# A change to a kernel

A Trainium2 kernel in raw Bass. Each change is traced through the code before it is run; then its result is given, and at the end why.

## The inputs

From the reference program:

~~~python
kernel_name = 'mk_gnn_resnorm_d2_gnn_r8_1b3ecb'
~~~

The reference program's inputs, by name, type and shape:

~~~text
x: float32 [6250, 256]
src: int32 [200000]
dst: int32 [200000]
edge_weight: float32 [200000]
node_vec: float32 [6250]
L0_gnn_gat_w: float32 [256, 256]
L0_gnn_gat_a_src: float32 [4, 64]
L0_gnn_gat_a_tgt: float32 [4, 64]
L0_gnn_gat_b: float32 [256]
L0_gnn_ln_local_g: float32 [256]
L0_gnn_ln_local_b: float32 [256]
L0_gnn_ln_global_g: float32 [256]
L0_gnn_ln_global_b: float32 [256]
L0_gnn_ln2_g: float32 [256]
L0_gnn_ln2_b: float32 [256]
L0_gnn_in_proj_w: float32 [512, 256]
L0_gnn_conv_w: float32 [256, 4]
L0_gnn_conv_b: float32 [256]
L0_gnn_x_proj_w: float32 [48, 256]
L0_gnn_dt_proj_w: float32 [256, 16]
L0_gnn_dt_proj_b: float32 [256]
L0_gnn_A_log: float32 [256, 16]
L0_gnn_D_param: float32 [256]
L0_gnn_out_proj_w: float32 [256, 256]
L0_gnn_wl: float32 [256, 256]
L0_gnn_wg: float32 [256, 256]
L0_gnn_ff1_w: float32 [512, 256]
L0_gnn_ff1_b: float32 [512]
L0_gnn_ff2_w: float32 [256, 512]
L0_gnn_ff2_b: float32 [256]
L1_gnn_W: float32 [256, 256]
L1_gnn_b: float32 [256]
L1_gnn_gamma: float32 [256]
L1_gnn_beta: float32 [256]
~~~

## The kernel

This version passes the check below. Parts that the changes do not touch are left out, as marked.

~~~python
from contextlib import ExitStack
import concourse.bass as bass
from concourse import mybir
F32 = mybir.dt.float32
BF16 = mybir.dt.bfloat16
I32 = mybir.dt.int32
ALU = mybir.AluOpType
ACT = mybir.ActivationFunctionType
AX = mybir.AxisListType
N, E, D = 6250, 200000, 256
HEADS, HD = 4, 64
TP = 125
TILES = N // TP
KB = 8
EDGES_SB = KB * TP
NSB = E // EDGES_SB
W = 48
NA = N + W + 6
ROW = D + HEADS
DSTATE, DCONV, DTR = 16, 4, 16
CH = 500
CT = CH // TP
NCH = -(-N // CH)
NP = NCH * CH
HI, LO = 98, 64
NHIST = HI * LO
SPLITS = 3
EPS = 1e-5
NEG = -3.0e38
class Link:
    def __init__(self, eng, sem):
        self.eng, self.sem, self.n = eng, sem, 0
# ... lines 33 to 36 left out
    def restart(self):
        self.eng.sem_clear(self.sem)
        self.n = 0
# ... lines 40 to 42 left out
    def sb(self, name, shape, dt=F32):
        return self.stack.enter_context(self.nc.sbuf_tensor(self.prefix + name, shape, dt))
    def ps(self, name, shape, dt=F32):
        return self.stack.enter_context(self.nc.psum_tensor(self.prefix + name, shape, dt))
    def sem(self, name):
        self.sems.append(self.nc.alloc_semaphore(self.prefix + name))
        return self.sems[-1]
# ... lines 50 to 52 left out
def rsqrt(v, link, out, value, half, square):
    MAGIC, STEPS = float(0x5F3759DF), 3
    link(v.tensor_scalar(out.bitcast(I32), value.bitcast(I32), 1, None, ALU.logical_shift_right))
    v.tensor_scalar(half, value, -0.5, None, ALU.mult)
    link(v.tensor_scalar(out.bitcast(I32), out.bitcast(I32), -1.0, MAGIC, ALU.mult, ALU.add))
    for _ in range(STEPS):
        link(v.tensor_tensor(square, out, out, ALU.mult))
        link(v.tensor_tensor(square, square, half, ALU.mult))
        link(v.scalar_tensor_tensor(out, square, 1.5, out, ALU.add, ALU.mult))
def tables_block(nc, A, S, K):
    G = 5
    GN = G * TP
    HC = 16
    HSTEPS = E // TP // HC
    with ExitStack() as stack:
        M = Parts(nc, stack, "tab_")
# ... lines 69 to 95 left out
        const_in, weights_in, dst_in, src_in = (M.sem(n) for n in ("const_in", "weights_in", "dst_in", "src_in"))
# ... lines 97 to 104 left out
        link_v, pad_ready, pad_out = M.sem("link_v"), M.sem("pad_ready"), M.sem("pad_out")
# ... lines 106 to 121 left out
                def step(i, last):
                    for par in range(2):
                        sp.wait_ge(proj_copied, i * (2 * G) + (par + 1) * G)
                        sp.dma_start(rows_dram[bass.ds(i * 2 + par, 1)].rearrange("a p j c -> (a p) j c"),
                                     rows[:, par, :, 0:ROW]).then_inc(rows_out[par], 16)
                        sp.wait_ge(rows_maxed, i * 2 + par + 1)
                        sp.dma_start(scores_dram[bass.ds(i * 2 + par, 1)].rearrange("a p j c -> (a p) j c"),
                                     split[:, par].rearrange("p j s h -> p j (s h)")).then_inc(scores_out[par], 16)
                        if not last:
                            sp.dma_start(xt[:, par], xT[:, :, bass.ds((i * 2 + par + 2) * GN, GN)]).then_inc(xt_in[par], 16)
# ... lines 132 to 163 left out
                def step(i, first):
                    for par in range(2):
                        pe.wait_ge(xt_in[par], (i + 1) * 16)
                        for j in range(G):
                            if not (first and par == 0):
                                pe.wait_ge(proj_copied, i * (2 * G) + (par - 1) * G + j + 1)
                            for k in range(2):
                                last = nc.tensor.matmul(psr[j][:, :], xt[:, par, k, j * TP:(j + 1) * TP], waug[:, k],
                                                        start=(k == 0), stop=(k == 1))
                            last.then_inc(proj_done, 1)
# ... lines 174 to 194 left out
                def step(i, first):
                    for par in range(2):
                        if not first:
                            act.wait_ge(rows_out[par], i * 16)
                            act.wait_ge(scores_out[par], i * 16)
                            act.wait_ge(rows_maxed, i * 2 + par - 1)
                        for j in range(G):
                            act.wait_ge(proj_done, i * (2 * G) + par * G + j + 1)
                            act.copy(rows[:, par, j], psr[j][:, :]).then_inc(proj_copied, 1)
# ... lines 204 to 261 left out
def ranks_block(nc, A, S, K):
    PADT = (NP - N) // TP
    with ExitStack() as stack:
        M = Parts(nc, stack, "rank_")
# ... lines 266 to 268 left out
        x_in, z_ready, z_out, rank_ready, scattered, link_v = (
            M.sem(n) for n in ("x_in", "z_ready", "z_out", "rank_ready", "scattered", "link_v"))
# ... lines 271 to 292 left out
def mamba_block(nc, A, S, K):
    ODD = [1.0 / 13, 1.0 / 11, 1.0 / 9, 1.0 / 7, 1.0 / 5, 1.0 / 3]
    with ExitStack() as stack:
        M = Parts(nc, stack, "mam_")
# ... lines 297 to 319 left out
        pos = M.sb("pos", [128, 2, CH])
# ... lines 321 to 335 left out
        params_in, x_in, x_turned, xT_ready = (M.sem(n) for n in ("params_in", "x_in", "x_turned", "xT_ready"))
# ... lines 337 to 342 left out
        y_ready, out_done, out_copied, stored = (M.sem(n) for n in ("y_ready", "out_done", "out_copied", "stored"))
        a_ready, history, init_ready, link_v, link_a = (M.sem(n) for n in ("a_ready", "history", "init_ready", "link_v", "link_a"))
        with nc.Block() as block:
            @block.sync
            def _(sp):
# ... lines 348 to 353 left out
                ys = S.ys.rearrange("(c j p) f -> c p j f", j=CT, p=TP)
                sp.dma_start(xr[:, :, :], xs[0]).then_inc(x_in, 16)
                def step(c, last):
                    if not last:
                        sp.wait_ge(x_turned, c + 1)
                        sp.dma_start(xr[:, :, :], xs[bass.ds(c + 1, 1)].rearrange("a p j f -> (a p) j f")).then_inc(x_in, 16)
                    sp.wait_ge(out_copied, (c + 1) * CT)
                    sp.dma_start(ys[bass.ds(c, 1)].rearrange("a p j f -> (a p) j f"), yrows[:, :, :]).then_inc(stored, 16)
# ... lines 362 to 534 left out
def edge_pass(nc, A, S, K, weighted):
# ... lines 536 to 543 left out
    with ExitStack() as stack:
        M = Parts(nc, stack, "gat_" if weighted else "gcn_")
# ... lines 546 to 554 left out
        psT = [M.ps(f"psT{i}", [128, 512]) for i in range(2)]
        if weighted:
# ... lines 557 to 568 left out
            emax = M.sb("emax", [TP, KB, HEADS])
# ... lines 570 to 589 left out
        link_v, ticks, credited = M.sem("link_v"), M.sem("ticks"), M.sem("credited")
        key_parts_in, key_ready, key_out, keys_in, col_done, col_copied = (
            M.sem(n) for n in ("key_parts_in", "key_ready", "key_out", "keys_in", "col_done", "col_copied"))
        rows_used = weighed if weighted else summed
        def in_rounds(eng, before, step, after):
            turns = eng.value_load(K.rounds[0:1, 0:1], min_val=1, max_val=-(-N // W))
# ... lines 596 to 607 left out
        def hold(eng, sem, value):
            eng.wait_ge(sem, value)
            eng.sem_inc(ticks, 1)
        with nc.Block() as block:
            @block.sync
            def _(sp):
                if weighted:
                    sp.dma_start(degrow[:, :], S.deg[0:N].rearrange("(t p) -> t p", p=TP)).then_inc(key_parts_in, 16)
                    sp.dma_start(noise[:, :], A.node_vec.rearrange("(t p) -> t p", p=TP)).then_inc(key_parts_in, 16)
                    sp.dma_start(tri[:, :], A.tri).then_inc(key_parts_in, 16)
# ... lines 618 to 625 left out
                def step(m, q, u):
                    s = q * 4 + u
                    n = m * 4 + u
                    hold(sp, summed, DONE(n - 4))
                    sp.dma_start(src[:, u], A.src_cols[bass.ds(s, 1)].rearrange("a p k -> (a p) k")).then_inc(src_in[u], 16)
                    sp.dma_start(dst[:, u], A.dst_cols[bass.ds(s, 1)].rearrange("a p k -> (a p) k")).then_inc(dst_in[u], 16)
                    if weighted:
                        hold(sp, b_done, DONE(n - 2))
                        at = sp.value_load(base_i[0:1, bass.ds(s, 1)], min_val=0, max_val=N)
                        sp.dma_start(dstrow[:, u % 2], A.dst[bass.ds(s * EDGES_SB, EDGES_SB)].partition_broadcast(W)
                                     ).then_inc(dstrow_in[u % 2], 16)
                        sp.dma_start(tscore[:, u % 2], S.stgt[bass.ds(at, W), :]).then_inc(tscore_in[u % 2], 16)
                in_rounds(sp, before, step, nothing)
                if weighted:
                    sp.wait_ge(emax_ready, 1)
                    sp.dma_start(S.emax.rearrange("(p a) -> p a", a=1), emax1[:, :]).then_inc(emax_out, 16)
                    sp.wait_ge(emax_out, 16)
                    sp.dma_start(emaxall[:, :], S.emax.partition_broadcast(TP)).then_inc(emax_in, 16)
            @block.gpsimd
            def _(pool):
                pool.wait_ge(credited, 1)
                def step(m, q, u):
                    s = q * 4 + u
                    hold(pool, src_in[u], (m + 1) * 16)
                    hold(pool, rows_used, DONE(m * 4 + u - 4))
                    for k in range(KB):
                        pool.indirect_dma_start(rows[:, u, k, :], None, table,
                                                bass.IndirectOffsetOnAxis(ap=src[:, u, k:k + 1], axis=0)).then_inc(rows_in[u], 16)
                in_rounds(pool, nothing, step, nothing)
            @block.tensor
            def _(pe):
                if weighted:
                    pe.wait_ge(key_ready, 1)
                    nc.tensor.transpose(psT[0][0:TP, 0:TILES], keyrow[:, :],
                                        K.ident[0:TILES, 0:TILES]).then_inc(col_done, 1)
# ... lines 661 to 699 left out
            def _(act):
                if weighted:
                    act.wait_ge(col_done, 1)
                    act.copy(keycol[:, :], psT[0][0:TP, 0:TILES]).then_inc(col_copied, 1)
                act.wait_ge(credited, 1)
                def copy_sums(n, u):
                    act.wait_ge(summed, DONE(n))
                    act.wait_ge(turned, DONE(n - 2))
                    act.copy(part[:, u % 2], psA[u % 2][:, 0:cols]).then_inc(copied, 1)
                def step(m, q, u):
                    n = m * 4 + u
                    if weighted:
                        act.wait_ge(scored, DONE(n))
                        act.wait_ge(summed, DONE(n - 2))
                        act.activation(wrows[:, u % 2, :, D:ROW], expo[:, u % 2], ACT.Exp).then_inc(w_ready, 1)
                    if not (isinstance(q, int) and q == 0 and u == 0):
                        copy_sums(n - 1, (u - 1) % 4)
# ... lines 717 to 720 left out
            def _(v):
# ... lines 722 to 767 left out
                def scores(m, s, u):
# ... lines 769 to 779 left out
                    v.tensor_tensor(expo[:, u % 2], score[:, :, :], bound[:, :, :], ALU.subtract).then_inc(scored, 1)
                    link(v.tensor_tensor(masked[:, :, :], score[:, :, :], outside[:, u].unsqueeze(2).to_broadcast([TP, KB, HEADS]), ALU.add))
                    link(v.tensor_tensor(emax[:, :, :], emax[:, :, :], masked[:, :, :], ALU.max))
                def window(s):
                    return v.value_load(base_i[0:1, bass.ds(s, 1)], min_val=0, max_val=N)
                def add_sums(m, u, at):
                    n = m * 4 + u
                    hold(v, turned, DONE(n))
                    there = K.sums[:, :, bass.ds(at, W)]
                    if weighted:
                        v.tensor_tensor(K.den[:, bass.ds(at, W)], K.den[:, bass.ds(at, W)], psT[u % 2][0:HEADS + 1, 2 * W:3 * W], ALU.add)
                    v.tensor_tensor(there, there, psT[u % 2][:, 0:2 * W].rearrange("p (k w) -> p k w", k=2), ALU.add).then_inc(added, 1)
                    hold(v, added, DONE(n))
                def weigh(m, s, u):
                    v.wait_ge(w_ready, DONE(m * 4 + u))
                    v.tensor_tensor(wrows[:, u % 2, :, 0:D].rearrange("p k (h f) -> p k h f", h=HEADS),
                                    rows[:, u, :, 0:D].rearrange("p k (h f) -> p k h f", h=HEADS),
                                    wrows[:, u % 2, :, D:ROW].unsqueeze(3).to_broadcast([TP, KB, HEADS, HD]), ALU.mult).then_inc(weighed, 1)
                def before(r):
                    link.restart()
                    select(r * QUADS, 0, 0)
                    select(r * QUADS, 1, 1)
                    if weighted:
                        hold(v, keys_in, (r + 1) * 16)
                def step(m, q, u):
                    s = q * 4 + u
                    known = isinstance(s, int)
                    if u == 0:
                        link.restart()
                    if weighted:
                        scores(m, s, u)
                    if not (known and s >= NSB - 2):
                        select(m + (u + 2) // 4, s + 2, (u + 2) % 4)
                    if weighted:
                        weigh(m, s, u)
                    at = None if known and s == 0 else window(s - 1)
                    if weighted:
                        rank_piece(q, u)
                    if at is not None:
                        add_sums(m - (1 if u == 0 else 0), (u - 1) % 4, at)
                    if known and s == NSB - 1:
                        add_sums(m, u, window(s))
                def after(r):
                    link.restart()
                    link(v.tensor_scalar(base[:, :], base[:, :], float(W), float(N), ALU.add, ALU.min))
                    v.tensor_copy(base_i[:, :], base[0:1, :]).then_inc(base_ready, 1)
                in_rounds(v, before, step, after)
                if weighted:
                    link.restart()
                    v.tensor_reduce(emax1[:, :], emax[:, :, :], axis=AX.XY, op=ALU.max).then_inc(emax_ready, 1)
                    v.wait_ge(emax_in, 16)
                    link(v.tensor_reduce(K.emax[:, :], emaxall[:, :], axis=AX.X, op=ALU.max))
        M.close()
def nodes_block(nc, A, S, K):
# ... lines 834 to 839 stand in the diff
        ff1 = M.sb("ff1", [128, 2, 2 * D])
# ... lines 841 to 867 stand in the diff
        var, rstd, half, square = (M.sb(n, [TP, G]) for n in ("var", "rstd", "half", "square"))
        psR = M.ps("psR", [TP, G, 512])
        psT = M.ps("psT", [128, 2, 512])
# ... lines 871 to 892 stand in the diff
                for t, a in ((wgate[:, 0:2], A.wlT), (wgate[:, 2:4], A.wgT), (ff1[:, :, :], A.ff1_wT), (ff2[:, :, :], A.ff2_wT)):
# ... lines 894 to 997 stand in the diff
                v.wait_ge(weights_in, 96)
                def vec(n):
                    return vecs[:, n].unsqueeze(1).to_broadcast([TP, G, D])
                def layer_norm(out, t, gain=None, shift=None, signal=None):
                    for j in range(G):
                        last = v.bn_stats(stats[:, j], t[:, j])
                    link(last)
                    for j in range(G):
                        last = v.bn_aggr(mv[:, j], stats[:, j])
                    link(last)
                    link(v.tensor_scalar(var[:, :], mv[:, :, 1], EPS, None, ALU.add))
                    rsqrt(v, link, rstd[:, :], var[:, :], half[:, :], square[:, :])
                    for j in range(G):
# ... lines 1011 to 1063 stand in the diff
    CHUNKS = N // CN
    with ExitStack() as stack:
        M = Parts(nc, stack, "out_")
        w = M.sb("w", [128, 2, D])
        vec = M.sb("vec", [128, 3, 2])
        dinv = M.sb("dinv", [128, N])
        g = M.sb("g", [128, 2, CN])
        o = M.sb("o", [128, 2, N])
        stats = M.sb("stats", [128, 2, CHUNKS, 6])
        mv = M.sb("mv", [128, 2, 2])
        gain = M.sb("gain", [128, 2])
        shift = M.sb("shift", [128, 2])
        act_o = M.sb("act_o", [128, 2, CN])
        x1 = M.sb("x1", [TP, 2, D])
        res = M.sb("res", [TP, 2, D])
        stat1 = M.sb("stat1", [TP, 2, 6])
        mv1 = M.sb("mv1", [TP, 2, 2])
        y = M.sb("y", [TP, 2, D])
        var, half, square = (M.sb(n, [128, 2]) for n in ("var", "half", "square"))
        rstd = M.sb("rstd", [TP, 2])
        psO = M.ps("psO", [128, 2, 512])
        psT = M.ps("psT", [TP, 2, 512])
        weights_in, dinv_in, g_ready, o_done, scaled, o_ready = (M.sem(n) for n in ("weights_in", "dinv_in", "g_ready", "o_done", "scaled", "o_ready"))
        norm_ready, relu_ready, turned, x1_in, y_ready, stored = (M.sem(n) for n in ("norm_ready", "relu_ready", "turned", "x1_in", "y_ready", "stored"))
        stat_ready, link_v, link_a, ticks = (M.sem(n) for n in ("stat_ready", "link_v", "link_a", "ticks"))
        def hold(eng, sem, value):
            eng.wait_ge(sem, value)
            eng.sem_inc(ticks, 1)
        def chunks(eng, step):
            step(0, True)
            with eng.Fori(1, CHUNKS) as c:
                step(c, False)
        def by_chunk(dram, c):
            return dram.rearrange("(g j p) c -> g p j c", j=2, p=TP)[bass.ds(c, 1)].rearrange("a p j c -> (a p) j c")
        with nc.Block() as block:
            @block.sync
            def _(sp):
                sp.dma_start(w[:, :, :], A.gcn_w.rearrange("(k p) n -> p k n", p=128)).then_inc(weights_in, 16)
                sp.dma_start(vec[:, :, :], A.colvecs).then_inc(weights_in, 16)
                sp.dma_start(dinv[:, :], S.dinv.partition_broadcast(128)).then_inc(dinv_in, 16)
                def step(c, first):
                    if not first:
                        hold(sp, y_ready, c)
                    sp.dma_start(x1[:, :, :], by_chunk(S.x1, c)).then_inc(x1_in, 16)
                    hold(sp, y_ready, c + 1)
                    sp.dma_start(by_chunk(out, c), y[:, :, :]).then_inc(stored, 16)
                chunks(sp, step)
                sp.wait_ge(stored, 16 * CHUNKS)
            @block.tensor
            def _(pe):
                pe.wait_ge(weights_in, 32)
                def product(c, first):
                    if not first:
# ... lines 1117 to 1122 left out
                def turn(c, first):
                    hold(pe, relu_ready, c + 1)
                    if not first:
                        hold(pe, y_ready, c)
                    for j in range(2):
                        for k in range(2):
                            last = nc.tensor.transpose(psT[:, j, k * 128:(k + 1) * 128], act_o[:, k, j * TP:(j + 1) * TP], K.ident[:, :])
                    last.then_inc(turned, 1)
# ... lines 1131 to 1133 left out
            def _(act):
                def bias(c, first):
# ... lines 1136 to 1139 left out
                def relu(c, first):
# ... lines 1141 to 1144 left out
                    last.then_inc(relu_ready, 1)
                act.wait_ge(weights_in, 32)
# ... lines 1147 to 1150 left out
            def _(v):
                link = Link(v, link_v)
                v.wait_ge(dinv_in, 16)
                def scale(c, first):
                    v.wait_ge(o_done, c + 1)
                    v.tensor_tensor(o[:, :, bass.ds(c * CN, CN)], psO[:, :, 0:CN],
                                    dinv[:, bass.ds(c * CN, CN)].unsqueeze(1).to_broadcast([128, 2, CN]), ALU.mult).then_inc(scaled, 1)
# ... lines 1158 to 1170 left out
                v.tensor_tensor(shift[:, :], vec[:, 2], shift[:, :], ALU.subtract).then_inc(norm_ready, 1)
                link.restart()
                def last_norm(c, first):
# ... lines 1174 to 1185 left out
                    if not first:
                        v.wait_ge(stored, c * 16)
# ... lines 1188 to 1192 left out
def build(nc, A, out):
    S, K = Named(), Named()
    S.proj = nc.dram_tensor("proj_rows", (N, ROW), F32).ap()
    S.stgt = nc.dram_tensor("target_scores", (NA, SPLITS * HEADS), BF16).ap()
    S.smax = nc.dram_tensor("source_maxima", (TP * HEADS,), F32).ap()
    S.low = nc.dram_tensor("window_lows", (NSB,), F32).ap()
    S.span = nc.dram_tensor("superblock_widths", (NSB,), F32).ap()
    S.deg = nc.dram_tensor("out_degrees", (NHIST,), F32).ap()
    S.key = nc.dram_tensor("keys", (N,), F32).ap()
    S.rank = nc.dram_tensor("ranks", (N,), I32).ap()
    S.xs = nc.dram_tensor("ordered_rows", (NP, D), F32).ap()
    S.ys = nc.dram_tensor("mamba_rows", (NP, D), F32).ap()
    S.x1 = nc.dram_tensor("x1_rows", (N, D), F32).ap()
    S.x1d = nc.dram_tensor("x1_scaled_rows", (N, D), F32).ap()
    S.dinv = nc.dram_tensor("degree_scales", (N,), F32).ap()
    S.emax = nc.dram_tensor("score_maxima", (TP,), F32).ap()
    with ExitStack() as stack:
        P = Parts(nc, stack, "")
        K.ident = P.sb("ident", [128, 128])
        K.iota = P.sb("iota", [128, 128])
        K.pidx = P.sb("pidx", [128, 1])
        K.steps = P.sb("steps", [1, 132])
        K.low = P.sb("low", [128, NSB])
        K.smax = P.sb("smax", [TP, HEADS])
        K.rounds = P.sb("rounds", [1, 1], I32)
        K.rank = P.sb("rank", [TP, TILES], I32)
        K.smaller = P.sb("smaller", [TP, 4 * TILES])
        K.ties = P.sb("ties", [TP, TILES])
        K.sums = P.sb("sums", [128, 2, NA])
        K.den = P.sb("den", [HEADS + 1, NA])
        K.emax = P.sb("emax", [TP, 1])
# ... lines 1224 to 1232 left out
def layout(inputs):
# ... lines 1234 to 1241 left out
    halves = lambda a: np.ascontiguousarray(a.reshape(2, 128, -1).transpose(1, 0, 2))
# ... lines 1243 to 1273 left out
~~~

## The check

Each version is built for the chip and then run in the instruction-level simulator with its race detector on. The run must end, and the outputs must be finite and agree with the reference within bounds. A version can fail by a data race, a semaphore race, a deadlock, NaN or inf, wrong values, a read of memory that it has not written, or a refusal by the build. The simulator fills memory that was never written with NaN and refuses most reads of bytes that still belong to an earlier tile. The race detector takes semaphore waits and drains, with what follows from them, as order. Queue order serves between TensorE's matmuls and transposes, except in the row-tile case below; on another engine it does not order a compute instruction's write after an earlier compute instruction's read, whatever the distance. It also counts as data races, when nothing orders them, two engines on one PSUM bank and 32-partition quadrant, reads included; two matmuls from different row tiles of one tiling mode into one bank and quadrant; and two Pool instructions in which different Q7 cores both read or both write the same 16 partitions, the cores being counted from each operand's start partition. A wait on an engine's compute instruction covers its earlier compute instructions. Most reads of SBUF or PSUM bytes last written under another tensor's name are refused, padding included.

## Change 1, to the kernel above

~~~diff
--- before.py
+++ after.py
@@ -834,6 +834,9 @@
     G = 2
     GN = G * TP
     GROUPS = N // GN
+    ENTER, MIX, FEED, LEAVE = range(4)
+    TURNS = GROUPS + LEAVE
+    assert TURNS % 4 == 0
     with ExitStack() as stack:
         M = Parts(nc, stack, "node_")
         wgate = M.sb("wgate", [128, 4, D])
@@ -841,27 +844,27 @@
         ff2 = M.sb("ff2", [128, 4, D])
         ff1_b = M.sb("ff1_b", [128, 4])
         vecs = M.sb("vecs", [TP, 8, D])
-        x = M.sb("x", [TP, G, D])
-        ym = M.sb("ym", [TP, G, D])
-        tsc = M.sb("tsc", [TP, G, SPLITS, HEADS], BF16)
-        rank = M.sb("rank", [TP, G], I32)
+        x = M.sb("x", [TP, 4, G, D])
+        ym = M.sb("ym", [TP, 2, G, D])
+        tsc = M.sb("tsc", [TP, 2, G, SPLITS, HEADS], BF16)
+        rank = M.sb("rank", [TP, 2, G], I32)
         sumsT = M.sb("sumsT", [128, 2, GN])
         denT = M.sb("denT", [HEADS + 1, GN])
         eps_e = M.sb("eps_e", [TP, G, HEADS])
         den = M.sb("den", [TP, G, HEADS])
-        count = M.sb("count", [TP, G])
-        dinv = M.sb("dinv", [TP, G])
+        dinv = M.sb("dinv", [TP, 4, G])
         pre = M.sb("pre", [TP, G, D])
         low = M.sb("low", [TP, G, D])
         pos = M.sb("pos", [TP, G, D])
-        hl = M.sb("hl", [TP, G, D])
-        ha = M.sb("ha", [TP, G, D])
+        hl = M.sb("hl", [TP, 2, G, D])
+        ha = M.sb("ha", [TP, 2, G, D])
         gate = M.sb("gate", [TP, G, D])
-        h = M.sb("h", [TP, G, D])
+        h = M.sb("h", [TP, 2, G, D])
         f = M.sb("f", [TP, G, D])
-        x1 = M.sb("x1", [TP, G, D])
-        x1d = M.sb("x1d", [TP, G, D])
-        hT = M.sb("hT", [128, 4, GN])
+        x1 = M.sb("x1", [TP, 2, G, D])
+        x1d = M.sb("x1d", [TP, 2, G, D])
+        gT = M.sb("gT", [128, 4, GN])
+        hT = M.sb("hT", [128, 2, GN])
         rT = M.sb("rT", [128, 4, GN])
         stats = M.sb("stats", [TP, G, 6])
         mv = M.sb("mv", [TP, G, 2])
@@ -871,22 +874,36 @@
         psG = M.ps("psG", [TP, G, 512])
         psF = M.ps("psF", [128, 2, 512])
         GAT_B, LL_G, LL_B, LG_G, LG_B, L2_G, L2_B, FF2_B = range(8)
-        weights_in, x_in, rank_ready, ym_in = (M.sem(n) for n in ("weights_in", "x_in", "rank_ready", "ym_in"))
-        slices_ready, rows_turned, bound_ready, eps_ready = (M.sem(n) for n in ("slices_ready", "rows_turned", "bound_ready", "eps_ready"))
-        pre_ready, elu_ready, normed, hT_done, hT_ready = (M.sem(n) for n in ("pre_ready", "elu_ready", "normed", "hT_done", "hT_ready"))
+        weights_in, rank_ready = (M.sem(n) for n in ("weights_in", "rank_ready"))
+        stored = [M.sem(f"stored{i}") for i in range(2)]
+        x_in = [M.sem(f"x_in{i}") for i in range(4)]
+        tsc_in = [M.sem(f"tsc_in{i}") for i in range(2)]
+        ym_in = [M.sem(f"ym_in{i}") for i in range(2)]
+        slices_ready, rows_turned, bound_ready, eps_ready, rows_used = (
+            M.sem(n) for n in ("slices_ready", "rows_turned", "bound_ready", "eps_ready", "rows_used"))
+        pre_ready, elu_ready, normed, g_turned, g_copied = (M.sem(n) for n in ("pre_ready", "elu_ready", "normed", "g_turned", "g_copied"))
         gate_done, gate_ready, h_ready, h_turned, h_copied = (M.sem(n) for n in ("gate_done", "gate_ready", "h_ready", "h_turned", "h_copied"))
-        ff1_done, relu_ready, ff2_done, x1_ready, x1_turned, x1_copied = (M.sem(n) for n in (
-            "ff1_done", "relu_ready", "ff2_done", "x1_ready", "x1_turned", "x1_copied"))
-        stored, link_v, link_a, ticks, sums_taken = (M.sem(n) for n in ("stored", "link_v", "link_a", "ticks", "sums_taken"))
+        ff1_done, relu_ready, ff2_done, ff2_used, x1_ready, x1_turned, x1_copied = (M.sem(n) for n in (
+            "ff1_done", "relu_ready", "ff2_done", "ff2_used", "x1_ready", "x1_turned", "x1_copied"))
+        link_v, link_a, ticks = (M.sem(n) for n in ("link_v", "link_a", "ticks"))
         def hold(eng, sem, value):
             eng.wait_ge(sem, value)
             eng.sem_inc(ticks, 1)
-        def groups(eng, step):
-            step(0, True)
-            with eng.Fori(1, GROUPS) as g:
-                step(g, False)
-        def by_group(dram):
-            return dram.rearrange("(g j p) c -> g p j c", j=G, p=TP)
+        def turns(eng, turn):
+            def run(i, u):
+                known = isinstance(i, int)
+                turn(i, u, lambda lag: not known or 0 <= i - lag < GROUPS)
+            for u in range(4):
+                run(u, u)
+            with eng.Fori(1, TURNS // 4 - 1) as q:
+                for u in range(4):
+                    run(q * 4 + u, u)
+            for u in range(4):
+                run(TURNS - 4 + u, u)
+        def by_group(dram, g):
+            return dram.rearrange("(g j p) c -> g p j c", j=G, p=TP)[bass.ds(g, 1)].rearrange("a p j c -> (a p) j c")
+        def later(i, n):
+            return not isinstance(i, int) or i >= n
         with nc.Block() as block:
             @block.sync
             def _(sp):
@@ -894,104 +911,151 @@
                     sp.dma_start(t, a.rearrange("(k p) n -> p k n", p=128)).then_inc(weights_in, 16)
                 sp.dma_start(ff1_b[:, :], A.ff1_b).then_inc(weights_in, 16)
                 sp.dma_start(vecs[:, :, :], A.rowvecs.partition_broadcast(TP)).then_inc(weights_in, 16)
-                def step(g, first):
-                    if not first:
-                        hold(sp, x1_ready, g)
-                    sp.dma_start(x[:, :, :], by_group(A.x)[bass.ds(g, 1)].rearrange("a p j c -> (a p) j c")).then_inc(x_in, 16)
-                    sp.dma_start(tsc[:, :, :, :].rearrange("p j s h -> p j (s h)"), by_group(S.stgt[0:N])[bass.ds(g, 1)].rearrange("a p j c -> (a p) j c")).then_inc(x_in, 16)
-                    hold(sp, x1_ready, g + 1)
-                    sp.dma_start(by_group(S.x1)[bass.ds(g, 1)].rearrange("a p j c -> (a p) j c"), x1[:, :, :]).then_inc(stored, 16)
-                    sp.dma_start(by_group(S.x1d)[bass.ds(g, 1)].rearrange("a p j c -> (a p) j c"), x1d[:, :, :]).then_inc(stored, 16)
-                    with nc.allow_non_contiguous_dma(reason="one value a node"):
-                        sp.dma_start(by_group(S.dinv.rearrange("(n c) -> n c", c=1))[bass.ds(g, 1)].rearrange("a p j c -> (a p) j c"),
-                                     dinv[:, :].unsqueeze(2)).then_inc(stored, 16)
-                groups(sp, step)
-                sp.wait_ge(stored, 48 * GROUPS)
+                def load(g, u):
+                    sp.dma_start(x[:, u], by_group(A.x, g)).then_inc(x_in[u], 16)
+                    sp.dma_start(tsc[:, u % 2].rearrange("p j s h -> p j (s h)"), by_group(S.stgt[0:N], g)).then_inc(tsc_in[u % 2], 16)
+                load(0, 0)
+                def turn(i, u, on):
+                    if on(ENTER) and not (isinstance(i, int) and i + 1 >= GROUPS):
+                        if later(i, 1):
+                            hold(sp, bound_ready, i)
+                        if later(i, 3):
+                            hold(sp, x1_ready, i - 2)
+                        load(i + 1, (u + 1) % 4)
+                    if on(FEED):
+                        g = i - FEED
+                        hold(sp, x1_ready, g + 1)
+                        sp.dma_start(by_group(S.x1, g), x1[:, u % 2]).then_inc(stored[(u - FEED) % 2], 16)
+                        sp.dma_start(by_group(S.x1d, g), x1d[:, u % 2]).then_inc(stored[(u - FEED) % 2], 16)
+                        with nc.allow_non_contiguous_dma(reason="one value a node"):
+                            sp.dma_start(by_group(S.dinv.rearrange("(n c) -> n c", c=1), g),
+                                         dinv[:, (u - FEED) % 4].unsqueeze(2)).then_inc(stored[(u - FEED) % 2], 16)
+                turns(sp, turn)
+                sp.wait_ge(stored[0], 48 * ((GROUPS + 1) // 2))
+                sp.wait_ge(stored[1], 48 * (GROUPS // 2))
             @block.gpsimd
             def _(pool):
-                def step(g, first):
-                    if not first:
-                        hold(pool, x1_ready, g)
-                    pool.tensor_copy(rank[:, :], K.rank[:, bass.ds(g * G, G)]).then_inc(rank_ready, 1)
-                    hold(pool, rank_ready, g + 1)
-                    for j in range(G):
-                        pool.indirect_dma_start(ym[:, j, :], None, S.ys, bass.IndirectOffsetOnAxis(ap=rank[:, j:j + 1], axis=0)).then_inc(ym_in, 16)
-                groups(pool, step)
+                def turn(i, u, on):
+                    if on(ENTER):
+                        if later(i, 2):
+                            hold(pool, rows_used, i - 1)
+                        pool.tensor_copy(rank[:, u % 2], K.rank[:, bass.ds(i * G, G)]).then_inc(rank_ready, 1)
+                        hold(pool, rank_ready, i + 1)
+                        for j in range(G):
+                            pool.indirect_dma_start(ym[:, u % 2, j, :], None, S.ys,
+                                                    bass.IndirectOffsetOnAxis(ap=rank[:, u % 2, j:j + 1], axis=0)).then_inc(ym_in[u % 2], 16)
+                turns(pool, turn)
             @block.tensor
             def _(pe):
                 pe.wait_ge(weights_in, 96)
-                def step(g, first):
-                    hold(pe, slices_ready, g + 1)
-                    if not first:
-                        pe.wait_ge(x1_copied, g)
-                    for j in range(G):
-                        for half in range(2):
-                            nc.tensor.transpose(psR[:, j, half * 128:(half + 1) * 128], sumsT[:, half, j * TP:(j + 1) * TP], K.ident[:, :])
-                        last = nc.tensor.transpose(psR[:, j, D:D + HEADS + 1], denT[:, j * TP:(j + 1) * TP], K.ident[0:HEADS + 1, 0:HEADS + 1])
-                    last.then_inc(rows_turned, 1)
-                    hold(pe, normed, g + 1)
-                    for j in range(G):
-                        for k in range(4):
-                            row = (hl, ha)[k // 2][:, j, (k % 2) * 128:(k % 2 + 1) * 128]
-                            last = nc.tensor.transpose(psT[:, k // 2, (k % 2) * GN + j * TP:(k % 2) * GN + (j + 1) * TP], row, K.ident[0:TP, 0:TP])
-                    last.then_inc(hT_done, 1)
-                    hold(pe, hT_ready, g + 1)
-                    for j in range(G):
-                        for k in range(4):
-                            last = nc.tensor.matmul(psG[:, j, 0:D], hT[:, k, j * TP:(j + 1) * TP], wgate[:, k], start=(k == 0), stop=(k == 3))
-                    last.then_inc(gate_done, 1)
-                    hold(pe, h_ready, g + 1)
-                    for j in range(G):
-                        for k in range(2):
-                            last = nc.tensor.transpose(psT[:, 0, k * GN + j * TP:k * GN + (j + 1) * TP], h[:, j, k * 128:(k + 1) * 128], K.ident[0:TP, 0:TP])
-                    last.then_inc(h_turned, 1)
-                    hold(pe, h_copied, g + 1)
-                    for m in range(4):
-                        for k in range(2):
-                            last = nc.tensor.matmul(psF[:, m // 2, (m % 2) * GN:(m % 2 + 1) * GN], ff1[:, k, m * 128:(m + 1) * 128], hT[:, k],
-                                                    start=(k == 0), stop=(k == 1))
-                    last.then_inc(ff1_done, 1)
-                    hold(pe, relu_ready, g + 1)
-                    for j in range(G):
-                        for k in range(4):
-                            last = nc.tensor.matmul(psG[:, j, 0:D], rT[:, k, j * TP:(j + 1) * TP], ff2[:, k], start=(k == 0), stop=(k == 3))
-                    last.then_inc(ff2_done, 1)
-                    hold(pe, x1_ready, g + 1)
-                    for j in range(G):
-                        for k in range(2):
-                            last = nc.tensor.transpose(psT[:, 0, k * GN + j * TP:k * GN + (j + 1) * TP], x1d[:, j, k * 128:(k + 1) * 128], K.ident[0:TP, 0:TP])
-                    last.then_inc(x1_turned, 1)
-                groups(pe, step)
+                small = K.ident[0:TP, 0:TP]
+                def turn(i, u, on):
+                    if on(ENTER):
+                        hold(pe, slices_ready, i + 1)
+                        if later(i, 1):
+                            hold(pe, rows_used, i)
+                        for j in range(G):
+                            for k in range(2):
+                                nc.tensor.transpose(psR[:, j, k * 128:(k + 1) * 128], sumsT[:, k, j * TP:(j + 1) * TP], K.ident[:, :])
+                            last = nc.tensor.transpose(psR[:, j, D:D + HEADS + 1], denT[:, j * TP:(j + 1) * TP], K.ident[0:HEADS + 1, 0:HEADS + 1])
+                        last.then_inc(rows_turned, 1)
+                    if on(MIX):
+                        s = (u - MIX) % 2
+                        hold(pe, normed, i - MIX + 1)
+                        if later(i, LEAVE + 1):
+                            hold(pe, x1_copied, i - LEAVE)
+                        for j in range(G):
+                            for k in range(4):
+                                row = (hl, ha)[k // 2][:, s, j, (k % 2) * 128:(k % 2 + 1) * 128]
+                                last = nc.tensor.transpose(psT[:, k // 2, (k % 2) * GN + j * TP:(k % 2) * GN + (j + 1) * TP], row, small)
+                        last.then_inc(g_turned, 1)
+                        hold(pe, g_copied, i - MIX + 1)
+                        if later(i, FEED + 1):
+                            hold(pe, ff2_used, i - FEED)
+                        for j in range(G):
+                            for k in range(4):
+                                last = nc.tensor.matmul(psG[:, j, 0:D], gT[:, k, j * TP:(j + 1) * TP], wgate[:, k], start=(k == 0), stop=(k == 3))
+                        last.then_inc(gate_done, 1)
+                    if on(FEED):
+                        g = i - FEED
+                        s = (u - FEED) % 2
+                        hold(pe, h_ready, g + 1)
+                        for j in range(G):
+                            for k in range(2):
+                                last = nc.tensor.transpose(psT[:, 0, k * GN + j * TP:k * GN + (j + 1) * TP], h[:, s, j, k * 128:(k + 1) * 128], small)
+                        last.then_inc(h_turned, 1)
+                        hold(pe, h_copied, g + 1)
+                        for m in range(4):
+                            for k in range(2):
+                                last = nc.tensor.matmul(psF[:, m // 2, (m % 2) * GN:(m % 2 + 1) * GN], ff1[:, k, m * 128:(m + 1) * 128], hT[:, k],
+                                                        start=(k == 0), stop=(k == 1))
+                        last.then_inc(ff1_done, 1)
+                        hold(pe, relu_ready, g + 1)
+                        if on(MIX):
+                            hold(pe, gate_ready, i - MIX + 1)
+                        for j in range(G):
+                            for k in range(4):
+                                last = nc.tensor.matmul(psG[:, j, 0:D], rT[:, k, j * TP:(j + 1) * TP], ff2[:, k], start=(k == 0), stop=(k == 3))
+                        last.then_inc(ff2_done, 1)
+                    if on(LEAVE):
+                        g = i - LEAVE
+                        s = (u - LEAVE) % 2
+                        hold(pe, x1_ready, g + 1)
+                        if on(FEED):
+                            hold(pe, h_copied, i - FEED + 1)
+                        for j in range(G):
+                            for k in range(2):
+                                last = nc.tensor.transpose(psT[:, 1, k * GN + j * TP:k * GN + (j + 1) * TP], x1d[:, s, j, k * 128:(k + 1) * 128], small)
+                        last.then_inc(x1_turned, 1)
+                turns(pe, turn)
             @block.scalar
             def _(act):
                 link = Link(act, link_a)
                 halves = lambda t: t.rearrange("p (k n) -> p k n", k=2)
                 act.wait_ge(weights_in, 96)
-                def step(g, first):
-                    link.restart()
+                def slices(g, first):
+                    if not first:
+                        hold(act, rows_turned, g)
                     act.copy(sumsT[:, :, :], K.sums[:, :, bass.ds(g * GN, GN)])
                     act.copy(denT[:, :], K.den[:, bass.ds(g * GN, GN)]).then_inc(slices_ready, 1)
-                    act.wait_ge(bound_ready, g + 1)
-                    act.activation(eps_e[:, :, :], den[:, :, :], ACT.Exp, scale=-1.0, bias=K.emax[:, 0:1]).then_inc(eps_ready, 1)
-                    act.wait_ge(pre_ready, g + 1)
-                    act.activation(pos[:, :, :], pre[:, :, :], ACT.Relu)
-                    act.activation(low[:, :, :], low[:, :, :], ACT.Exp).then_inc(elu_ready, 1)
-                    act.wait_ge(hT_done, g + 1)
-                    for kk in range(2):
-                        last = act.copy(hT[:, 2 * kk:2 * kk + 2], halves(psT[:, kk, 0:2 * GN]))
-                    last.then_inc(hT_ready, 1)
-                    act.wait_ge(gate_done, g + 1)
-                    link(act.activation(gate[:, :, :], psG[:, :, 0:D], ACT.Exp, scale=-1.0))
-                    act.activation(gate[:, :, :], gate[:, :, :], ACT.Copy, bias=1.0).then_inc(gate_ready, 1)
-                    act.wait_ge(h_turned, g + 1)
-                    act.copy(hT[:, 0:2], halves(psT[:, 0, 0:2 * GN])).then_inc(h_copied, 1)
-                    act.wait_ge(ff1_done, g + 1)
-                    for m in range(4):
-                        last = act.activation(rT[:, m], psF[:, m // 2, (m % 2) * GN:(m % 2 + 1) * GN], ACT.Relu, bias=ff1_b[:, m:m + 1])
-                    last.then_inc(relu_ready, 1)
-                    hold(act, x1_turned, g + 1)
-                    act.copy(K.sums[:, :, bass.ds(g * GN, GN)], halves(psT[:, 0, 0:2 * GN])).then_inc(x1_copied, 1)
-                groups(act, step)
+                slices(0, True)
+                def turn(i, u, on):
+                    if u == 0:
+                        link.restart()
+                    if on(MIX):
+                        g = i - MIX
+                        act.wait_ge(g_turned, g + 1)
+                        for k in range(2):
+                            last = act.copy(gT[:, 2 * k:2 * k + 2], halves(psT[:, k, 0:2 * GN]))
+                        last.then_inc(g_copied, 1)
+                    if on(ENTER):
+                        act.wait_ge(bound_ready, i + 1)
+                        act.activation(eps_e[:, :, :], den[:, :, :], ACT.Exp, scale=-1.0, bias=K.emax[:, 0:1]).then_inc(eps_ready, 1)
+                        if not (isinstance(i, int) and i + 1 >= GROUPS):
+                            slices(i + 1, False)
+                    if on(MIX):
+                        g = i - MIX
+                        act.wait_ge(gate_done, g + 1)
+                        if later(i, 2):
+                            act.wait_ge(h_ready, g)
+                        act.activation(gate[:, :, :], psG[:, :, 0:D], ACT.Tanh, scale=0.5).then_inc(gate_ready, 1)
+                    if on(ENTER):
+                        act.wait_ge(pre_ready, i + 1)
+                        act.activation(pos[:, :, :], pre[:, :, :], ACT.Relu)
+                        act.activation(low[:, :, :], low[:, :, :], ACT.Exp).then_inc(elu_ready, 1)
+                    if on(FEED):
+                        g = i - FEED
+                        act.wait_ge(h_turned, g + 1)
+                        act.copy(hT[:, :, :], halves(psT[:, 0, 0:2 * GN])).then_inc(h_copied, 1)
+                        act.wait_ge(ff1_done, g + 1)
+                        for m in range(4):
+                            last = act.activation(rT[:, m], psF[:, m // 2, (m % 2) * GN:(m % 2 + 1) * GN], ACT.Relu, bias=ff1_b[:, m:m + 1])
+                        last.then_inc(relu_ready, 1)
+                    if on(LEAVE):
+                        g = i - LEAVE
+                        hold(act, x1_turned, g + 1)
+                        act.copy(K.sums[:, :, bass.ds(g * GN, GN)], halves(psT[:, 1, 0:2 * GN])).then_inc(x1_copied, 1)
+                turns(act, turn)
             @block.vector
             def _(v):
                 link = Link(v, link_v)
@@ -1011,53 +1075,70 @@
                         last = v.tensor_scalar(out[:, j], t[:, j], mv[:, j, 0:1], rstd[:, j:j + 1], ALU.subtract, ALU.mult)
                     link(last)
                     if gain is not None:
-                        link(v.tensor_tensor(out[:, :, :], out[:, :, :], vec(gain), ALU.mult))
-                        last = v.tensor_tensor(out[:, :, :], out[:, :, :], vec(shift), ALU.add)
+                        link(v.tensor_tensor(out, out, vec(gain), ALU.mult))
+                        last = v.tensor_tensor(out, out, vec(shift), ALU.add)
                         last.then_inc(signal, 1) if signal is not None else link(last)
-                def step(g, first):
-                    link.restart()
-                    v.wait_ge(x_in, (g + 1) * 32)
-                    link(v.tensor_reduce(den[:, :, :], tsc[:, :, :, :].rearrange("p j s h -> p j h s"), axis=AX.X, op=ALU.add))
-                    link(v.tensor_tensor(den[:, :, :], den[:, :, :], K.smax[:, :].unsqueeze(1).to_broadcast([TP, G, HEADS]), ALU.add))
-                    v.scalar_tensor_tensor(den[:, :, :], den[:, :, :], 0.2, den[:, :, :], ALU.mult, ALU.max).then_inc(bound_ready, 1)
-                    v.wait_ge(ym_in, (g + 1) * 16 * G)
-                    link(v.tensor_tensor(ha[:, :, :], x[:, :, :], ym[:, :, :], ALU.add))
-                    layer_norm(ha, ha, LG_G, LG_B)
-                    v.wait_ge(rows_turned, g + 1)
-                    v.wait_ge(eps_ready, g + 1)
-                    if not first:
-                        v.wait_ge(stored, g * 48)
-                    link(v.scalar_tensor_tensor(den[:, :, :], eps_e[:, :, :], 1e-16, psR[:, :, D:D + HEADS], ALU.mult, ALU.add))
-                    link(v.tensor_scalar(var[:, :], psR[:, :, D + HEADS], 1.0, None, ALU.add))
-                    rsqrt(v, link, dinv[:, :], var[:, :], half[:, :], square[:, :])
-                    link(v.tensor_scalar(den[:, :, :], den[:, :, :], 1e-37, None, ALU.max))
-                    link(v.reciprocal(den[:, :, :], den[:, :, :]))
-                    link(v.tensor_tensor(pre[:, :, :].rearrange("p j (h f) -> p j h f", h=HEADS),
-                                         psR[:, :, 0:D].rearrange("p j (h f) -> p j h f", h=HEADS),
-                                         den[:, :, :].unsqueeze(3).to_broadcast([TP, G, HEADS, HD]), ALU.mult))
-                    link(v.tensor_tensor(pre[:, :, :], pre[:, :, :], x[:, :, :], ALU.add))
-                    link(v.tensor_tensor(pre[:, :, :], pre[:, :, :], vec(GAT_B), ALU.add))
-                    v.tensor_scalar(low[:, :, :], pre[:, :, :], 0.0, None, ALU.min).then_inc(pre_ready, 1)
-                    v.wait_ge(elu_ready, g + 1)
-                    link(v.scalar_tensor_tensor(hl[:, :, :], low[:, :, :], -1.0, pos[:, :, :], ALU.add, ALU.add))
-                    layer_norm(hl, hl, LL_G, LL_B, normed)
-                    v.wait_ge(normed, g + 1)
-                    link(v.tensor_tensor(h[:, :, :], hl[:, :, :], ha[:, :, :], ALU.subtract))
-                    v.wait_ge(gate_ready, g + 1)
-                    link(v.reciprocal(gate[:, :, :], gate[:, :, :]))
-                    link(v.tensor_tensor(h[:, :, :], h[:, :, :], gate[:, :, :], ALU.mult))
-                    v.tensor_tensor(h[:, :, :], h[:, :, :], ha[:, :, :], ALU.add).then_inc(h_ready, 1)
-                    v.wait_ge(h_ready, g + 1)
-                    link(v.tensor_tensor(x1[:, :, :], h[:, :, :], vec(FF2_B), ALU.add))
-                    v.wait_ge(ff2_done, g + 1)
-                    link(v.tensor_tensor(f[:, :, :], x1[:, :, :], psG[:, :, 0:D], ALU.add))
-                    layer_norm(f, f, L2_G, L2_B)
-                    link(v.tensor_tensor(f[:, :, :], f[:, :, :], x[:, :, :], ALU.add))
-                    layer_norm(x1, f)
-                    for j in range(G):
-                        last = v.tensor_scalar(x1d[:, j], x1[:, j], dinv[:, j:j + 1], None, ALU.mult)
-                    last.then_inc(x1_ready, 1)
-                groups(v, step)
+                def turn(i, u, on):
+                    if u == 0:
+                        link.restart()
+                    if on(ENTER):
+                        xg, hag, hlg = x[:, u], ha[:, u % 2], hl[:, u % 2]
+                        hold(v, x_in[u], (i - u + 4) * 4)
+                        hold(v, tsc_in[u % 2], (i - u % 2 + 2) * 8)
+                        if later(i, 2):
+                            hold(v, g_turned, i - 1)
+                        link(v.tensor_reduce(den[:, :, :], tsc[:, u % 2].rearrange("p j s h -> p j h s"), axis=AX.X, op=ALU.add))
+                        link(v.tensor_tensor(den[:, :, :], den[:, :, :], K.smax[:, :].unsqueeze(1).to_broadcast([TP, G, HEADS]), ALU.add))
+                        v.scalar_tensor_tensor(den[:, :, :], den[:, :, :], 0.2, den[:, :, :], ALU.mult, ALU.max).then_inc(bound_ready, 1)
+                        v.wait_ge(ym_in[u % 2], (i - u % 2 + 2) * 8 * G)
+                        link(v.tensor_tensor(hag, xg, ym[:, u % 2], ALU.add))
+                        layer_norm(hag, hag, LG_G, LG_B)
+                        hold(v, rows_turned, i + 1)
+                        hold(v, eps_ready, i + 1)
+                        if later(i, 4):
+                            hold(v, stored[u % 2], (i - u % 2 - 2) * 24)
+                        link(v.scalar_tensor_tensor(den[:, :, :], eps_e[:, :, :], 1e-16, psR[:, :, D:D + HEADS], ALU.mult, ALU.add))
+                        link(v.tensor_scalar(var[:, :], psR[:, :, D + HEADS], 1.0, None, ALU.add))
+                        rsqrt(v, link, dinv[:, u], var[:, :], half[:, :], square[:, :])
+                        link(v.tensor_scalar(den[:, :, :], den[:, :, :], 1e-37, None, ALU.max))
+                        link(v.reciprocal(den[:, :, :], den[:, :, :]))
+                        v.tensor_tensor(pre[:, :, :].rearrange("p j (h f) -> p j h f", h=HEADS),
+                                        psR[:, :, 0:D].rearrange("p j (h f) -> p j h f", h=HEADS),
+                                        den[:, :, :].unsqueeze(3).to_broadcast([TP, G, HEADS, HD]), ALU.mult).then_inc(rows_used, 1)
+                        hold(v, rows_used, i + 1)
+                        link(v.tensor_tensor(pre[:, :, :], pre[:, :, :], xg, ALU.add))
+                        link(v.tensor_tensor(pre[:, :, :], pre[:, :, :], vec(GAT_B), ALU.add))
+                        v.tensor_scalar(low[:, :, :], pre[:, :, :], 0.0, None, ALU.min).then_inc(pre_ready, 1)
+                    if on(MIX):
+                        s = (u - MIX) % 2
+                        if later(i, MIX + 2):
+                            hold(v, h_turned, i - MIX - 1)
+                        link(v.tensor_tensor(h[:, s], hl[:, s], ha[:, s], ALU.subtract))
+                        hold(v, gate_ready, i - MIX + 1)
+                        link(v.scalar_tensor_tensor(h[:, s], gate[:, :, :], 1.0, h[:, s], ALU.add, ALU.mult))
+                        v.scalar_tensor_tensor(h[:, s], h[:, s], 0.5, ha[:, s], ALU.mult, ALU.add).then_inc(h_ready, 1)
+                    if on(ENTER):
+                        hold(v, elu_ready, i + 1)
+                        link(v.scalar_tensor_tensor(hlg, low[:, :, :], -1.0, pos[:, :, :], ALU.add, ALU.add))
+                        layer_norm(hlg, hlg, LL_G, LL_B, normed)
+                    if on(FEED):
+                        g = i - FEED
+                        s = (u - FEED) % 2
+                        if later(i, FEED + 2):
+                            hold(v, stored[s], (g - s) * 24)
+                            hold(v, x1_turned, g - 1)
+                        hold(v, h_ready, g + 1)
+                        link(v.tensor_tensor(f[:, :, :], h[:, s], vec(FF2_B), ALU.add))
+                        hold(v, ff2_done, g + 1)
+                        v.tensor_tensor(f[:, :, :], f[:, :, :], psG[:, :, 0:D], ALU.add).then_inc(ff2_used, 1)
+                        hold(v, ff2_used, g + 1)
+                        layer_norm(f[:, :, :], f[:, :, :], L2_G, L2_B)
+                        link(v.tensor_tensor(f[:, :, :], f[:, :, :], x[:, (u - FEED) % 4], ALU.add))
+                        layer_norm(x1[:, s], f[:, :, :])
+                        for j in range(G):
+                            last = v.tensor_scalar(x1d[:, s, j], x1[:, s, j], dinv[:, (u - FEED) % 4, j:j + 1], None, ALU.mult)
+                        last.then_inc(x1_ready, 1)
+                turns(v, turn)
         M.close()
 def output_block(nc, A, S, K, out):
     CN = 2 * TP
~~~

### Trace

1. The hunks in diff order:
   - Constants: `ENTER, MIX, FEED, LEAVE` = 0..3, `TURNS` = 25 + 3 = 28.
   - Buffers: `x` and `dinv` get 4 slots; `ym`, `tsc`, `rank`, `hl`, `ha`, `h`, `x1`, `x1d` get 2. `gT` is split from `hT`, and `count` goes.
   - Semaphores: per-slot `x_in`, `tsc_in`, `ym_in`, `stored`; new `rows_used`, `g_turned`, `g_copied`, `ff2_used`.
   - `turns` replaces `groups`.
   - SP: loads one group ahead; stores in FEED.
   - Pool: row gather by slot.
   - PE: four stages over `psR`, `psT`, `psG`, `psF`.
   - ACT: stages reordered, gate becomes Tanh.
   - DVE: stages interleaved.

2. Loop. `turns` runs i = 0..3 as integers, q = 1..5 gives i = 4..23 as registers, then i = 24..27 as integers. `on(lag)` is true throughout 4..23, where lags 0..3 give groups 1..23, all in 0..24. At the tail:
   - i=24: everything on.
   - i=25: ENTER off; MIX 24, FEED 23, LEAVE 22.
   - i=26: MIX off (25 is not below 25); FEED 24, LEAVE 23.
   - i=27: only LEAVE 24.

3. Space. PSUM is unchanged: four tensors of two banks make 8. SBUF grows by about 20 KiB per partition. `K.sums` is 50432 bytes, `K.den` 25216, and this block's large tiles total roughly 75 KiB, well under 208 KiB. Space is not the question.

4. Load semaphores. `(i - u + 4) * 4` gives 16 at i=0, 32 at i=4. `(i - u % 2 + 2) * 8` gives 16 at i=0 and 1, 32 at i=2. `ym_in` is twice that, matching two gathers per group. Could a later DMA fill an earlier count? `load(i+1)` follows `bound_ready >= i`, which follows DVE's wait for group i-1, the last user of that `tsc` slot. The `x` slot follows `x1_ready >= i-2`, covering group i-3. Neither can be filled early.

5. Stores. `stored` gets 48 per group by parity. At i=4, DVE's ENTER waits `(4-0-2)*24` = 48, so group 0's `dinv` has left slot 0. FEED at i=4 waits `(2-0)*24` = 48 for `x1` slot 0. The final waits, 48*13 and 48*12, fit groups 0..24.

6. Pool. `hold(pool, rows_used, i - 1)` means group i-2 passed DVE's `rows_used`, which comes after its `ym_in` wait and its read of `ym`. That frees both `rank` and `ym` slots.

7. Gate maths. 0.5*(1+tanh(z/2)) is the sigmoid; `(gate + 1) * (hl - ha)`, then times 0.5 plus `ha`, equals the old mix. The gate rewrite waits `h_ready >= g`, which covers group g-1's reader.

8. Deadlock, steady turn i. PE's ENTER needs `slices_ready` i+1, made in ACT's turn i-1. ACT's `slices(i+1)` needs `rows_turned` i+1, made by PE's ENTER of turn i. DVE reaches `pre_ready` before holding `gate_ready`; ACT makes `gate_ready` before waiting `pre_ready`, and that gate's own waits are `gate_done` from PE and `h_ready` from DVE's previous turn. PE's `ff2_used` i-2 and `x1_copied` i-3 come from turn i-1. There is no cycle.

9. `psG` in a middle turn, i=10. The gate product (group 9) first holds `ff2_used >= 8`, so DVE has read groups 0..7. FEED then writes group 8 after `hold(pe, gate_ready, i - MIX + 1)`, so ACT has read the gate. Both hazards are closed, but the ff2 write relies on the `ff2_used` hold that sits inside `if on(MIX)`.

10. `psG` at the tail. What replaces that hold at i=26, where MIX is off? In turn 25 PE writes group 23 and raises `ff2_done` to 24. DVE's turn 25 then reads it: `v.tensor_tensor(f[:, :, :], f[:, :, :], psG[:, :, 0:D], ALU.add).then_inc(ff2_used, 1)`, making `ff2_used` 24. In turn 26 PE rewrites the same banks with group 24's ff2. Its waits beforehand are:
    - `x1_ready >= 23` in turn 25's LEAVE, from DVE's turn 24.
    - `h_ready >= 25`, from DVE's turn 25 MIX, which precedes that turn's FEED read.
    - `h_copied >= 25` and `relu_ready >= 25`, from ACT's turn 26.

    Does ACT carry DVE's read across? ACT's turn 25 waits `gate_done`, `h_ready >= 24`, `h_turned`, `ff1_done` and `x1_turned >= 23`; turn 26 up to its relu waits only `h_turned` and `ff1_done`, both from PE. None follows DVE's FEED read of turn 25. `ff2_used >= 24` is waited on by DVE alone. A TensorE write and a VectorE read of the same `psG` banks and quadrants are therefore unordered. The Trainium skill's PSUM page says the hardware neither arbitrates nor stalls such a pair and raises a collision.

11. `psT` bank 1 raises the same question. Middle turns hold `x1_copied >= i-3` in MIX. At i=26 MIX is off, yet `h_copied >= 25` comes after ACT's group 22 copy in ACT's order, so that turn closes. At i=27 FEED is off as well: PE has only `hold(pe, x1_ready, 25)` before transposing group 24 into `psT[:, 1, ...]`. ACT's copy of group 23, last in its turn 26, reads that bank and signals `x1_copied` 24. DVE's path to `x1_ready` 25 goes through `stored`, `x1_turned >= 23`, `h_ready` and `ff2_done` 25, the last reaching ACT only at `relu_ready`, before that copy. This is a second unordered pair.

12. Remaining places. `psR` is guarded by `rows_used`, and the tail has no later write. `psF` is rewritten only after `relu_ready` of the previous group. `gT` is rewritten after ACT waited `gate_done`; `hT` after `ff1_done`. `x1d` is guarded against PE by `x1_turned >= g-1` and against the stores by `stored`. The `ha` slot is guarded by `g_turned` and by DVE's own link waits after its MIX read. The body of `Link.__call__` is left out; its use here has the old form. Each new slot is written before its first read, by load, gather, Pool's `tensor_copy` or DVE.

13. Weighing. Steady turns are ordered and the values look right. As MIX and FEED switch off, the waits inside them vanish while the PSUM rewrites they protected remain. The first is `psG` at turn 26, then `psT` bank 1 at turn 27. Favourable timing may separate the accesses, but for these pairs the detector takes only semaphore waits and drains, with what follows from them, as order, so a data race is the expected first failure.

Verdict before the run: it fails with a data race (chance of passing: 6 in 100).

### Result

The version failed with a data race.

~~~text
PsumBankConflict: PSUM bank conflict (core 0): PE WRITE(node_psG) and the earlier DVE READ(node_psG) both use PSUM bank 4, partitions 0-31, and nothing orders them: the earlier instruction is DVE instruction #8341 and engine PE is only synchronized with DVE instructions through #8339.
Prior Instruction I-7367 : DVE TensorTensor out=[dt.float32@node_f_set:[[512, 125], [1, 512]]] in=[dt.float32@node_f_set:[[512, 125], [1, 512]], dt.float32@node_psG_set:[[1024, 125], [512, 2], [1, 256]]] op=AluOpType.add  update:S[node_ff2_used]++1
Current Instruction I-5063 :  PE Matmult out=[dt.float32@node_psG_set:[[1024, 125], [1, 256]]] in=[dt.float32@node_ff2_set:[[1024, 128], [1, 256]], dt.float32@node_rT_set:[[1000, 128], [1, 125]]] start_tensor_calc=True stop_tensor_calc=False tile_size=(128, 128) tile_position=(0, 0) 
~~~

## Trying a fix

Step 10 found it: the PE write is group 24's first `ff2` matmul into `node_psG` bank 4 at i=26, and DVE #8341 is group 23's `ff2_used` read. Step 11's second pair, `psT` bank 1 at i=27, needs its own wait. Each belongs beside its write.

~~~diff
--- before.py
+++ after.py
@@ -994,4 +994,6 @@
                         if on(MIX):
                             hold(pe, gate_ready, i - MIX + 1)
+                        if later(i, FEED + 1):
+                            hold(pe, ff2_used, g)
                         for j in range(G):
                             for k in range(4):
@@ -1004,4 +1006,6 @@
                         if on(FEED):
                             hold(pe, h_copied, i - FEED + 1)
+                        if later(i, LEAVE + 1):
+                            hold(pe, x1_copied, g)
                         for j in range(G):
                             for k in range(2):
~~~

At i=26 PE now holds `ff2_used >= 24`, and at i=27 `x1_copied >= 24`, so both rewrites follow the last read. Middle turns already hold the same counts in MIX. Neither wait can close a cycle: the counts come from DVE's turn 25 and ACT's turn 26, which depend on earlier PE work only. The next increment of each semaphore follows the PE work behind the hold. Output values or left-out lines remain the main risk. Chance of passing: 90 in 100.

The patched version passed the check.

The pass confirms that the two holds order both rewrites for the check; the patched version was not run on a chip. The patch cures the fault at its writes. No run tested the `x1_copied` hunk alone, so its need rests on the code. In middle turns both holds repeat counts that MIX has already waited for, so they add no order. Only the overlap at the tail that raced is given up. The printed code shows no further place to mend.

## Why change 1 failed

The deciding rule comes from the check's description and the Trainium skill's PSUM page: a PE write and a DVE read of one bank and quadrant must be ordered. Hardware does not arbitrate: an overlap on a chip raises `PSUM_COLLISION`, and the colliding read can return wrong data. No run here shows whether the timing on a chip produces the overlap.

Before the change, `hold(pe, x1_ready, g + 1)` in each group followed DVE's read of `psG`, and `pe.wait_ge(x1_copied, g)` followed ACT's last read of `psT`.

The trace in hindsight. The forecast was right. Steps 10 and 11 decide it, and both hold when recounted. The failing run stopped at step 10's pair, so step 11's was never shown by a message. In the patched version it is closed at i=27 by `hold(pe, x1_copied, g)` with g=24; at i=26 that hold, 23, is redundant beside `h_copied`. The pass settles the space and deadlock doubts of steps 3 and 8 for the build and simulator only. Step 12 leaned on the left-out `Link` body.

To carry over. When a stage-skewed loop switches stages off at its tail, check for each access to a reused buffer that remains, in PSUM or SBUF, whether the wait protecting it sat inside a stage that no longer runs. If it did, replay the last turns with semaphore values to see whether a remaining wait still gives the order.
